# A change to a kernel

A Trainium2 kernel in raw Bass. Each change is traced through the code before it is run; then its result is given, and at the end why.

## The kernel

This version passes the check below. Parts that the changes do not touch are left out, as marked.

~~~python
import numpy as np
from contextlib import ExitStack
import concourse.bass as bass
from concourse import mybir
F32 = mybir.dt.float32
I32 = mybir.dt.int32
ALU = mybir.AluOpType
ACT = mybir.ActivationFunctionType
AX = mybir.AxisListType
P = 128
D = 128
H = 4
SUB = 4
TILE = P * SUB
# ... lines 15 to 20 stand in the diff
CH = P // H
HID = 256
HD = 64
# ... lines 24 to 31 left out
class Phase:
# ... lines 33 to 45 left out
    def sb(self, name, shape, dt=F32):
        return self.stack.enter_context(self.nc.sbuf_tensor(self.name + name, shape, dt))
    def ps(self, name, shape, dt=F32):
        return self.stack.enter_context(self.nc.psum_tensor(self.name + name, shape, dt))
    def sem(self, name):
        s = self.stack.enter_context(self.nc.semaphore(self.name + name))
        self.used.append(s)
        return s
    def sbs(self, name, shape, dt=F32, n=K):
        return [self.sb(f"{name}{k}", shape, dt) for k in range(n)]
    def sems(self, name, n=K):
        return [self.sem(f"{name}{k}") for k in range(n)]
# ... lines 58 to 61 left out
def edge_span(row, n, parts):
    return row[:, bass.ds(n * TILE, TILE)].to_broadcast([parts, TILE])
def broadcast_rows(sp, dst, src, done):
    sp.dma_start(dst, src.to_broadcast([P, dst.shape[1]])).then_inc(done, 16)
def wait_alone(eng, sem, value, own):
    eng.wait_ge(sem, value)
    eng.sem_inc(own, 1)
def gather(pool, out, table, index):
    return pool.indirect_dma_start(out=out, out_offset=None, in_=table,
                                   in_offset=bass.IndirectOffsetOnAxis(ap=index, axis=0))
# ... lines 72 to 79 left out
class Norm:
    def __init__(self, m, name, apart=False, ring=K):
# ... lines 82 to 85 left out
        self.stats_done, self.own, self.mv_done = (m.sem(f"{name}_{n}") for n in ("stats_done", "own", "mv_done"))
# ... lines 87 to 91 left out
    def moments(self, dve, k, done):
        dve.wait_ge(self.stats_done, done)
        dve.sem_inc(self.own, 1)
# ... lines 95 to 97 left out
    def root(self, act, k, done, eps):
# ... lines 99 to 103 left out
    def invert(self, dve, k, done):
# ... lines 105 to 118 left out
def past(eng, sem, value):
    if not isinstance(value, int) or value > 0:
        eng.wait_ge(sem, value)
# ... lines 122 to 167 left out
def gine_edges(nc, g):
    N, flat, F = g.NTE, g.EP // P, 2 * K
    fills = g.NP // (TILE * K)
    with Phase(nc, "gine_edges_") as m:
        idx = g.idx
# ... lines 173 to 176 left out
        hs, ea, rows = m.sbs("hs", [P, SUB, D], n=F), m.sbs("ea", [P, SUB, D], n=6), m.sbs("rows", [P, TILE])
        keep, sumT = m.sbs("keep", [P, TILE], n=4), m.sbs("sumT", [P, TILE], n=3)
        turned, msgT, back = ([m.ps(f"{n}{j}", [P, TILE]) for j in range(2)] for n in ("turned", "msgT", "back"))
        norm = Norm(m, "norm")
        src_in, dst_in, rows_in, steps, idx_made, keep_made, stored = (
            m.sem(n) for n in ("src_in", "dst_in", "rows_in", "steps", "idx_made", "keep_made", "stored"))
        ea_in, keep_in, own = m.sems("ea_in", 6), m.sems("keep_in", 4), m.sem("own")
# ... lines 184 to 187 left out
        h_made, turned_done, msgT_made, scanned, back_done, rows_made = (
            m.sem(n) for n in ("h_made", "turned_done", "msgT_made", "scanned", "back_done", "rows_made"))
        with nc.Block() as block:
# ... lines 191 to 212 left out
            def _(pool):
# ... lines 214 to 220 left out
                def place(n):
# ... lines 222 to 289 left out
            def _(act):
# ... lines 291 to 297 left out
                def relu(n):
# ... lines 299 to 306 left out
def gine_mlp(nc, g):
# ... lines 308 to 310 left out
    with Phase(nc, "gine_mlp_") as m:
# ... lines 312 to 317 left out
        turned, hid, y = ([m.ps(f"{n}{j}", [P, TILE]) for j in range(2)] for n in ("turned", "hid", "y"))
# ... lines 319 to 323 left out
        h_made, s_made, turned_done, sT_made, hid_done, hidT_made, y_done, yT_made, y_measured = (
            m.sem(n) for n in ("h_made", "s_made", "turned_done", "sT_made", "hid_done", "hidT_made", "y_done", "yT_made", "y_measured"))
        own, steps, y_root, mv_ready = m.sem("own"), m.sem("steps"), m.sem("y_root"), m.sem("mv_ready")
        with nc.Block() as block:
# ... lines 328 to 431 left out
            def _(act):
# ... lines 433 to 439 left out
                def copy_turned(k, i):
                    n = i * NB + k
                    act.wait_ge(turned_done, n + 1)
                    past(act, hid_done, n + 1 - RING)
                    act.activation(sT[k % RING][:, :], turned[k % 2][:, :], ACT.Copy).then_inc(sT_made, 1)
# ... lines 445 to 454 left out
def gine_finish(nc, g):
    nb = g.NTN // NB
    with Phase(nc, "gine_finish_") as m:
# ... lines 458 to 460 left out
        beta, beta_in, shifted_made, own = m.sb("beta", [P, SUB, D]), m.sem("beta_in"), m.sem("shifted_made"), m.sem("own")
        rows = [m.ps(f"rows{j}", [P, SUB, D]) for j in range(RING)]
        edge_row, edge_made = m.sb("edge_row", [P, g.NTE, 2, 16], I32), m.sem("edge_made")
        norm = Norm(m, "norm", apart=True)
        tile_in, out = m.sems("tile_in"), m.sems("out")
        cleared, ident_made, eps_set = (m.sem(n) for n in ("cleared", "ident_made", "eps_set"))
        bT_made, rows_done, x1_made, h1_made = (m.sem(n) for n in ("bT_made", "rows_done", "x1_made", "h1_made"))
        with nc.Block() as block:
# ... lines 469 to 487 left out
            def _(pool):
                make_identity(pool, ident, ident_made, cleared)
                pool.wait_ge(beta_in, 16 * SUB)
                def add_beta(k, i):
                    r, n = k % RING, i * NB + k
                    wait_alone(pool, x1_made, n + 1, own)
                    past(pool, out[r], 16 * turns(k, i))
                    pool.tensor_tensor(hx[r][:, :, 1, :], x1[r][:, :, :], beta[:, :, :], ALU.add).then_inc(shifted_made, 1)
                pool.iota(edge_row[:, :, :, :], pattern=[[TILE, g.NTE], [1, 2], [0, 16]], base=g.NP + 2, channel_multiplier=SUB).then_inc(edge_made, 1)
                for n in range(g.NTN):
                    add_beta(n % NB, n // NB)
                    if n == 0:
                        wait_alone(pool, edge_made, 1, own)
                    e, s = n // 2, n % 2
                    scatter_last(pool, g.POS[:, :], g.idx[:, e, 10 + s:11 + s], edge_row[:, e, s, :], g.NP - 1).then_inc(g.placed, 16)
                pool.wait_ge(g.placed, 32 * g.NTN)
# ... lines 504 to 532 left out
            def _(act):
                act.wait_ge(eps_set, 1)
                def batch_norm(k, i):
# ... lines 536 to 538 left out
                    act.activation(bT[r][:, :], yT[r][:, :], ACT.Identity, bias=g.bn_shift[:, :], scale=g.bn_scale[:, :]).then_inc(bT_made, 1)
# ... lines 540 to 548 left out
class Masks:
    def __init__(self, nc, name, stack, J):
        sb = lambda n, shape: stack.enter_context(nc.sbuf_tensor(f"{name}{n}", shape, F32))
# ... lines 552 to 555 left out
    def load(self, sp, g, done):
        for b, table in enumerate((g.KEEP, g.KEEPN)):
# ... lines 558 to 561 left out
    def make(self, dve, loaded, steps, lead_made, turned, row):
        dve.wait_ge(loaded, 8 * 16)
        for b in range(2):
            order = slice(None, None, -1) if b else slice(None)
            dve.tensor_tensor_scan(self.lead[b][:, order], self.keep[b][:, order], self.keep[b][:, order], 1.0, ALU.mult, ALU.mult).then_inc(lead_made, 1)
            dve.wait_ge(turned, b + 1)
            dve.tensor_copy(self.whole[:, b, :], row(b)).then_inc(steps, 1)
            dve.wait_ge(steps, b + 1)
            dve.tensor_scalar(self.wholecut[:, b, :], self.whole[:, b, :], -1.0, BIG, ALU.add, ALU.mult)
    def turn(self, pe, lead_made, ident, turned, row):
        for b in range(2):
            pe.wait_ge(lead_made, b + 1)
            pe.matmul(row(b), self.lead[b][:, self.end(b):self.end(b) + 1], ident[:, :], start=True, stop=True).then_inc(turned, 1)
def conv_logits(nc, g, layer):
    N = g.NTE
    spread = layer == 1
    tile = (lambda j: N - 1 - j) if spread else (lambda j: j)
    cols = lambda j: slice(tile(j) * TILE, (tile(j) + 1) * TILE)
    each, R, X, L, Q, S = 64 if spread else 128, 6 if spread else 5, 5, 3 if spread else 2, 2, 3
    node = lambda d: layer * N + d
    with Phase(nc, f"conv_logits{layer}_") as m:
        ident, att = m.sb("ident", [P, P]), m.sb("att", [D, H, 32])
        wl, wsum = m.sb("wl", [D, H * D]), m.sb("wsum", [D, H * D])
# ... lines 585 to 591 stand in the diff
        logit = [m.sbs(f"logit{j}_", [P, TILE], n=L) for j in range(2)]
        x2, h3, eps = m.sbs("x2", [P, SUB, D], n=X), m.sbs("h3", [P, SUB, D], n=Q), m.sb("eps", [P, 1])
        norm = Norm(m, "norm", ring=X)
        x2_in, x3_out, h3_out, h3_made, x3_made = m.sems("x2_in", X), m.sems("x3_out", X), m.sems("h3_out", Q), m.sem("h3_made"), m.sem("x3_made")
        hsT_ps, hdT_ps = m.ps("hsT_ps", [P, TILE]), m.ps("hdT_ps", [P, TILE])
# ... lines 597 to 602 stand in the diff
        mask_row = lambda b: dots[b][0:1, 0:P]
        masks_in, mask_steps, lead_made, lead_turned = (m.sem(n) for n in ("masks_in", "mask_steps", "lead_made", "lead_turned"))
        turned_done, hd_turned, hdT_made, diff_made, mean_step = (
            m.sem(n) for n in ("turned_done", "hd_turned", "hdT_made", "diff_made", "mean_step"))
        z_done, sloped_made = ([m.sem(f"{n}{j}") for j in range(2)] for n in ("z_done", "sloped_made"))
        leaky_made, dots_done, logit_made = ([m.sem(f"{n}{j}") for j in range(2)] for n in ("leaky_made", "dots_done", "logit_made"))
        with nc.Block() as block:
            @block.sync
            def _(sp):
# ... lines 612 to 615 left out
                sp.wait_ge(att_set, 1)
                with nc.allow_non_contiguous_dma("a column of each head"):
                    sp.dma_start(att[:, :, 0:1], att_in.rearrange("d (h o) -> d h o", o=1)).then_inc(weights_in, 16)
# ... lines 619 to 626 stand in the diff
                def store_logits(j):
                    for c in range(2):
                        sp.wait_ge(logit_made[c], j + 1)
# ... lines 630 to 638 left out
                sweep(N, [(0, load if spread else store_rows), (3, store_logits), (4, store_node), (0, load_x2)])
# ... lines 640 to 646 left out
                if not spread:
                    for r in range(R):
                        sp.wait_ge(hdx_out[r], 16 * len(range(r, N, R)))
            @block.gpsimd
            def _(pool):
                make_identity(pool, ident, ident_made, cleared)
                def add_mlp_row(d):
                    wait_alone(pool, h3_made, d + 1, own)
# ... lines 655 to 673 stand in the diff
                pe.wait_ge(weights_made, 1)
                g.masks.turn(pe, lead_made, ident, lead_turned, mask_row)
                def turn(j):
                    if spread:
                        pe.wait_ge(hd_in[j % 4], 16 * (j // 4 + 1))
                    else:
                        pe.wait_ge(rows_in[j % R], rows0[j % R] + each * (j // R + 1))
                    past(pe, diff_made, j)
                    for s in range(SUB):
                        last = pe.transpose(hdT_ps[:, s * P:(s + 1) * P], hd[j % 4][:, s, :] if spread else hdx[j % R][:, s, 0, :], ident[:, :])
                    if spread:
                        last.then_inc(hd_turned, 1)
                        pe.wait_ge(rows_in[j % R], rows0[j % R] + each * (j // R + 1))
                    for s in range(SUB):
                        last = pe.transpose(hsT_ps[:, s * P:(s + 1) * P], hs[j % R][:, s, :], ident[:, :])
                    last.then_inc(turned_done, 1)
                def z_self(j):
                    pe.wait_ge(hdT_made, j + 1)
                    for h in range(H):
                        past(pe, leaky_made[1], H * (j - 1) + h + 1)
                        pe.matmul(z[h][:, :], wsum[:, h * D:(h + 1) * D], hdT[j % 3][:, :],
# ... lines 695 to 714 left out
            def _(act):
                def copy_dst(j):
                    act.wait_ge(turned_done, j + 1)
                    past(act, z_done[0], H * (j - 2))
                    past(act, diff_made, j - 2)
                    act.activation(hdT[j % 3][:, :], hdT_ps[:, :], ACT.Copy).then_inc(hdT_made, 1)
                def slope(c):
                    def step(j):
                        for h in range(H):
# ... lines 724 to 726 left out
                            act.activation(sloped[(H * (2 * j + c) + h) % S][:, :], z[h][:, :], ACT.Copy, scale=SLOPE).then_inc(sloped_made[c], 1)
# ... lines 728 to 739 left out
                sweep(N, [(1, slope(0)), (2, normalize), (2, copy_dots(1))] + ([] if spread else [(0, copy_dst)]) +
                      [(0, lambda d: norm.root(act, d % X, d + 1, eps)), (1, slope(1)), (1, copy_dots(0))])
            @block.vector
            def _(dve):
                if spread:
                    dve.memset(hdT[2][:, 0:1], 0.0).then_inc(tail_set, 1)
# ... lines 746 to 762 left out
                dve.tensor_scalar(g.wmean[:, :], g.wmean[:, :], 1.0 / H, None, ALU.mult)
                g.masks.make(dve, masks_in, mask_steps, lead_made, lead_turned, mask_row)
# ... lines 765 to 776 stand in the diff
                    dve.wait_ge(hdT_made, j + 1)
                    dve.tensor_tensor(g.diffT[:, cols(j)], hsT_ps[:, :], hdT[j % 3][:, :],
                                      ALU.subtract).then_inc(diff_made, 1)
# ... lines 780 to 797 left out
                sweep(N, [(1, leak(0)), (0, node_moments)] + ([(0, spread_dst)] if spread else []) + [(0, diff), (1, leak(1))] +
                      [(1, lambda d: norm.scales(dve, d % X, d + 1))] + ([] if spread else [(2, add_mlp_row)]))
def edge_softmax(nc, g, layer, self_loops, share, spread=0):
    J = g.EP // CH
    with Phase(nc, f"edge_softmax{layer}_") as m:
# ... lines 803 to 808 left out
        loaded, cleared, ident_made, steps, turn_done, diff_done, exp_done, asked, alpha_made, alpha_out = (
            m.sem(n) for n in ("loaded", "cleared", "ident_made", "steps", "turn_done", "diff_done", "exp_done", "asked", "alpha_made", "alpha_out"))
# ... lines 811 to 813 left out
        with nc.Block() as block:
# ... lines 815 to 826 left out
            def _(dve):
                count, turned = [0], [0]
                def step(instruction):
                    count[0] += 1
                    instruction.then_inc(steps, 1)
                    dve.wait_ge(steps, count[0])
                def turn():
                    dve.sem_inc(asked, 1)
                    turned[0] += 1
                    dve.wait_ge(turn_done, turned[0])
# ... lines 837 to 892 left out
            def _(pe):
# ... lines 894 to 903 left out
                if spread:
# ... lines 905 to 910 left out
def conv_aggregate(nc, g, layer):
    N, final = g.NTE, layer == 1
    bias_in, gamma_in, beta_in = g.conv_norms[layer]
    flat = lambda t: t[:, :, :].rearrange("p a d -> p (a d)")
    with Phase(nc, f"conv_aggregate{layer}_") as m:
        ident, eps, nought, avg = m.sb("ident", [P, P]), m.sb("eps", [P, 1]), m.sb("nought", [P, 1]), m.sb("avg", [D, D])
        gamma, row, bias, centred = m.sb("gamma", [P, D]), m.sb("row", [P, TILE]), m.sb("bias", [D, 1]), m.sb("centred", [D, 1])
        keep, alpha, weighed = m.sbs("keep", [P, TILE], n=3), m.sbs("alpha", [P, H, TILE], n=3), m.sbs("weighed", [P, H, TILE], n=2)
        sumT, sumB, hdT = m.sbs("sumT", [P, TILE], n=2), m.sbs("sumB", [P, TILE], n=2), m.sbs("hdT", [P, TILE], n=2)
        hd, xd = m.sbs("hd", [P, SUB, D], n=3), m.sbs("xd", [P, SUB, D], n=3) if final else None
        base, scaled, res = m.sbs("base", [P, SUB, D], n=4), m.sbs("scaled", [P, SUB, D], n=2), m.sbs("res", [P, SUB, D], n=3)
# ... lines 922 to 928 stand in the diff
        norm = Norm(m, "norm", apart=True, ring=3) if final else None
        keep_in, alpha_in, hd_in, xd_in = m.sems("keep_in", 3), m.sems("alpha_in", 3), m.sems("hd_in", 3), m.sems("xd_in", 3)
        h_stored, x_stored, own = m.sems("h_stored", 2), m.sems("x_stored", 2), m.sem("own")
        cleared, ident_made, set_once, weights_in, mean_done, centred_made, pos_copied = (
            m.sem(n) for n in ("cleared", "ident_made", "set_once", "weights_in", "mean_done", "centred_made", "pos_copied"))
        weighed_made, part_done, scanned, sumB_made, hd_turned, hdT_made, o_done = (
            m.sem(n) for n in ("weighed_made", "part_done", "scanned", "sumB_made", "hd_turned", "hdT_made", "o_done"))
        squared, std_made, rstd_made, scaled_made, base_made, res_made, h_made, x_made, masked, inverted = (
            m.sem(n) for n in ("squared", "std_made", "rstd_made", "scaled_made", "base_made", "res_made", "h_made", "x_made", "masked", "inverted"))
        with nc.Block() as block:
            @block.sync
            def _(sp):
# ... lines 941 to 945 left out
                def load(n):
# ... lines 947 to 952 left out
                    sp.dma_start(hd[n % 3][:, :, :], node_rows(g.H2, g.NTN + n) if final else rows(0)).then_inc(hd_in[n % 3], 16)
# ... lines 954 to 956 left out
                    sp.dma_start(keep[n % 3][:, :], edge_span(g.KEEP, n, P)).then_inc(keep_in[n % 3], 16)
                def store(n):
                    sp.wait_ge(h_made, n + 1)
                    sp.dma_start(node_rows(g.H3 if final else g.H2, g.NTN + n), h_out[n % 2][:, :, :]).then_inc(h_stored[n % 2], 16)
# ... lines 961 to 969 left out
            def _(pool):
# ... lines 971 to 973 left out
                def await_weighed(n):
                    wait_alone(pool, weighed_made, H * (n + 1), own)
                def make_base(n):
                    past(pool, res_made, n - 3)
                    wait_alone(pool, hd_in[n % 3], 16 * (n // 3 + 1), own)
                    if final:
                        wait_alone(pool, xd_in[n % 3], 16 * (n // 3 + 1), own)
                    pool.tensor_tensor(flat(base[n % 4]), flat(hd[n % 3]), flat(xd[n % 3]) if final else row[:, :], ALU.add).then_inc(base_made, 1)
# ... lines 982 to 989 left out
                    pool.wait_ge(res_made, n + 1)
                    past(pool, x_stored[n % 2], 16 * (n // 2))
                    pool.tensor_tensor(flat(x_out[n % 2]), flat(res[n % 3]), row[:, :], ALU.add).then_inc(x_made, 1)
# ... lines 993 to 1003 stand in the diff
                pe.wait_ge(ident_made, 2)
                pe.wait_ge(weights_in, 16 * (2 + SUB))
                pe.matmul(hd_ps[0][:, 0:1], avg[:, :], bias[:, :], start=True, stop=True).then_inc(mean_done, 1)
# ... lines 1007 to 1013 left out
                def turn_dst(n):
                    pe.wait_ge(hd_in[n % 3], 16 * (n // 3 + 1))
                    past(pe, hdT_made, n + 1 - T)
                    for s in range(SUB):
                        last = pe.transpose(hd_ps[n % T][:, s * P:(s + 1) * P], hd[n % 3][:, s, :], ident[:, :])
                    last.then_inc(hd_turned, 1)
                def combine(n):
                    past(pe, scaled_made, n - 3)
                    pe.wait_ge(hdT_made, n + 1)
                    pe.wait_ge(sumB_made, n + 1)
                    for s in range(SUB):
                        pe.matmul(o[n % 4][:, s, :], sumB[n % 2][:, s * P:(s + 1) * P], ident[:, :], start=True, stop=False)
                        last = pe.matmul(o[n % 4][:, s, :], hdT[n % 2][:, s * P:(s + 1) * P], g.wmean[:, :], start=False, stop=True)
                    last.then_inc(o_done, 1)
                sweep(N, [(2, combine), (1, turn_dst), (0, project)])
            @block.scalar
            def _(act):
                act.wait_ge(set_once, 2)
                act.wait_ge(centred_made, 1)
                def copy_dst(n):
                    act.wait_ge(hd_turned, n + 1)
                    past(act, o_done, n - 1)
                    act.activation(hdT[n % 2][:, :], hd_ps[n % T][:, :], ACT.Copy).then_inc(hdT_made, 1)
# ... lines 1037 to 1040 left out
                def square(n):
                    act.wait_ge(o_done, n + 1)
# ... lines 1043 to 1046 left out
                def root(n):
                    act.wait_ge(squared, n + 1)
                    past(act, rstd_made, n - 1)
                    act.activation(std[n % 2][:, :], power[n % 2][:, :], ACT.Sqrt, bias=eps[:, :], scale=1.0 / D).then_inc(std_made, 1)
# ... lines 1051 to 1060 left out
                steps = [(2, square), (2, root), (1, copy_dst), (1, add_bias)]
# ... lines 1062 to 1067 left out
            def _(dve):
# ... lines 1069 to 1087 left out
                def scale(n):
# ... lines 1089 to 1111 left out
                sweep(N, [(3, scale), (0, weigh), (1, scan)] + ([(5, last_stats), (6, last_scales)] if final else []))
def conv_nodes(nc, g, layer, final):
    nb = g.NTN // NB
# ... lines 1115 to 1117 left out
    with Phase(nc, f"conv_nodes{layer}_") as m:
# ... lines 1119 to 1122 left out
        h = m.sbs("h", [P, SUB, D])
        x = m.sbs("x", [P, SUB, D]) if final else None
        hT = m.sbs("hT", [P, TILE], n=2)
        base, scaled = (m.sbs(n, [P, SUB, D]) for n in ("base", "scaled"))
# ... lines 1127 to 1137 stand in the diff
        cleared, ident_made, set_once, weights_in, bias_step, wmean_step = (
            m.sem(n) for n in ("cleared", "ident_made", "set_once", "weights_in", "bias_step", "wmean_step"))
        turned_done, hT_made, o_done, base_made = (m.sem(n) for n in ("turned_done", "hT_made", "o_done", "base_made"))
        squared, std_made, rstd_made = (m.sem(n) for n in ("squared", "std_made", "rstd_made"))
        scaled_made, sum_made, all_made = (m.sem(n) for n in ("scaled_made", "sum_made", "all_made"))
        own = m.sem("own")
# ... lines 1144 to 1146 left out
        with nc.Block() as block:
            @block.sync
            def _(sp):
# ... lines 1150 to 1160 left out
                def load(k, i):
                    r, n = k % RING, i * NB + k
                    rows = lambda c: g.HX[bass.ds(n * TILE, TILE), c, :].rearrange("(p a) d -> p a d", p=P)
                    sp.dma_start(h[r][:, :, :], node_rows(g.H2, n) if final else rows(0)).then_inc(tile_in[r], 16)
                    if final:
                        sp.dma_start(x[r][:, :, :], rows(1)).then_inc(tile_in[r], 16)
                def freed(k, i):
                    sp.wait_ge(base_made, i * NB + k + 1)
                    sp.wait_ge(o_done, i * NB + k + 1)
                def store(k, i):
                    r, n = k % RING, i * NB + k
                    sp.wait_ge(sum_made if final else all_made, n + 1)
                    sp.dma_start(node_rows(g.X2 if final else g.H2, n), res[r][:, :, :]).then_inc(out[r], 16)
# ... lines 1174 to 1177 left out
            def _(pool):
                make_identity(pool, ident, ident_made, cleared)
                pool.wait_ge(weights_in, 16 * n_weights)
                def make_base(k, i):
                    r, n = k % RING, i * NB + k
                    past(pool, sum_made, n + 1 - RING)
                    wait_alone(pool, tile_in[r], n_in * (turns(k, i) + 1), own)
# ... lines 1185 to 1197 stand in the diff
                pe.wait_ge(bias_step, 3)
                pe.wait_ge(wmean_step, 4)
                if final:
# ... lines 1201 to 1208 left out
                def turn(k, i):
                    r, n = k % RING, i * NB + k
                    pe.wait_ge(tile_in[r], n_in * (turns(k, i) + 1))
                    past(pe, hT_made, n - 1)
                    for a in range(SUB):
                        last = pe.transpose(turned[k % 2][:, a * P:(a + 1) * P], h[r][:, a, :], ident[:, :])
                    last.then_inc(turned_done, 1)
                def project(k, i):
# ... lines 1217 to 1223 left out
                    pe.wait_ge(hT_made, n + 1)
                    for a in range(SUB):
                        last = pe.matmul(o[:, a, :], hT[k % 2][:, a * P:(a + 1) * P], wmean[:, :],
                                         start=False, stop=True, skip_group_check=True)
                    last.then_inc(o_done, 1)
                sweep(g.NTN, [(lag, at(step)) for lag, step in [(0, turn), (1, project)]])
            @block.vector
            def _(dve):
# ... lines 1232 to 1246 left out
                if final:
                    dve.memset(square_ones[:, :], 1.0).then_inc(set_once, 1)
                    dve.wait_ge(set_once, 2)
                    for j in range(2):
# ... lines 1251 to 1261 stand in the diff
                def scale(k, i):
                    r, n = k % RING, i * NB + k
# ... lines 1264 to 1272 left out
                def finish(k, i):
                    r, n = k % RING, i * NB + k
# ... lines 1275 to 1281 stand in the diff
                act.wait_ge(set_once, 1)
                if final:
                    act.wait_ge(preloaded, 1)
                    act.activation(bias_rows[:, :], flat(o_ps[0]), ACT.Copy).then_inc(preloaded, 1)
                    act.wait_ge(preloaded, 2)
                def preload(k, i):
# ... lines 1288 to 1290 left out
                def copy_turned(k, i):
                    n = i * NB + k
                    act.wait_ge(turned_done, n + 1)
                    past(act, o_done, n - 1)
                    act.activation(hT[k % 2][:, :], turned[k % 2][:, :], ACT.Copy).then_inc(hT_made, 1)
                def square(k, i):
                    r, n = k % RING, i * NB + k
                    act.wait_ge(o_done, n + 1)
# ... lines 1299 to 1302 left out
                def root(k, i):
# ... lines 1304 to 1306 left out
                    act.activation(std[r][:, :], power[r][:, :], ACT.Sqrt, bias=eps[:, :], scale=1.0 / D).then_inc(std_made, 1)
                def relu(k, i):
                    r, n = k % RING, i * NB + k
# ... lines 1310 to 1316 stand in the diff
    flat = lambda t: t[:, :, :].rearrange("p a d -> p (a d)")
    with Phase(nc, "gat_logits_") as m:
        ident, eps = m.sb("ident", [P, P]), m.sb("eps", [P, 1])
        a_rows, product, wa = m.sb("a_rows", [P, 2, HID]), m.sb("product", [D, 2, HID]), m.sb("wa", [D, 2, H])
        hs, hd, hdT = m.sbs("hs", [P, SUB, D]), m.sbs("hd", [P, SUB, D], n=4), m.sbs("hdT", [P, TILE], n=2)
        logit, logit_dst = m.sbs("logit", [H, TILE], n=2), m.sbs("logit_dst", [H, TILE], n=2)
        x3, h4, total = m.sbs("x3", [P, SUB, D], n=8), m.sbs("h4", [P, SUB, D], n=4), m.sbs("total", [P, SUB, D], n=4)
        hsT_ps, hdT_ps = ([m.ps(f"{n}{j}", [P, TILE]) for j in range(2)] for n in ("hsT_ps", "hdT_ps"))
        e_ps, d_ps = [m.ps(f"e_ps{j}", [H, TILE]) for j in range(2)], m.ps("d_ps", [H, TILE])
        norm = Norm(m, "norm")
        rows_in, rows0 = g.gathered, g.begin(g.gathered, 64, N, 7)
        hd_in = m.sems("hd_in", 4)
        x_in, h4_out, total_out, logit_out, own = m.sems("x_in", 8), m.sems("h4_out", 4), m.sems("total_out", 4), m.sems("logit_out", 2), m.sem("own")
        cleared, ident_made, weights_in, product_made, weights_made, eps_set = (
            m.sem(n) for n in ("cleared", "ident_made", "weights_in", "product_made", "weights_made", "eps_set"))
        turned_done, hdT_made, hsT_made, e_done, d_done, logit_dst_made, logit_made = (
            m.sem(n) for n in ("turned_done", "hdT_made", "hsT_made", "e_done", "d_done", "logit_dst_made", "logit_made"))
# ... lines 1334 to 1336 left out
        with nc.Block() as block:
            @block.sync
            def _(sp):
# ... lines 1340 to 1346 left out
                def load_dst(n):
                    past(sp, turned_done, n - 3)
                    sp.dma_start(hd[n % 4][:, :, :], node_rows(g.H3, M + n)).then_inc(hd_in[n % 4], 16)
# ... lines 1350 to 1369 left out
            def _(pool):
                make_identity(pool, ident, ident_made, cleared)
                for n in range(N):
                    if n >= 7:
                        wait_alone(pool, turned_done, n - 6, own)
                    for s in range(SUB):
                        gather(pool, hs[n % 7][:, s, :], g.H3[:, :], g.idx[:, n, 12 + s:13 + s]).then_inc(rows_in[n % 7], 16)
            @block.tensor
            def _(pe):
# ... lines 1379 to 1381 left out
                def turn(n):
                    pe.wait_ge(rows_in[n % 7], rows0[n % 7] + 64 * (n // 7 + 1))
                    pe.wait_ge(hd_in[n % 4], 16 * (n // 4 + 1))
# ... lines 1385 to 1390 left out
                    last.then_inc(turned_done, 1)
                def score(n):
                    pe.wait_ge(hdT_made, n + 1)
# ... lines 1394 to 1396 left out
                    pe.matmul(d_ps[:, :], wa[:, 1, :], hdT[n % 2][:, :], start=True, stop=True).then_inc(d_done, 1)
# ... lines 1398 to 1402 left out
            def _(act):
                act.wait_ge(eps_set, 1)
                def copy_dst(n):
                    act.wait_ge(turned_done, n + 1)
                    past(act, d_done, n - 1)
                    act.activation(hdT[n % 2][:, :], hdT_ps[n % 2][:, :], ACT.Copy).then_inc(hdT_made, 1)
# ... lines 1409 to 1422 left out
            def _(dve):
# ... lines 1424 to 1431 left out
                def copy_src(n):
                    dve.wait_ge(turned_done, n + 1)
# ... lines 1434 to 1451 left out
def gat_aggregate(nc, g):
    N = g.NTE
    flat = lambda t: t[:, :, :].rearrange("p a d -> p (a d)")
    with Phase(nc, "gat_aggregate_") as m:
# ... lines 1456 to 1464 left out
        xd_in = m.sems("xd_in", 5)
        alpha_in, keep_in, weights_in = m.sems("alpha_in", 4), m.sems("keep_in", 4), m.sem("weights_in")
        h4_out, base_out = m.sems("h4_out", 4), m.sems("base_out", 3)
        cleared, ident_made, tail_set, eps_set = (m.sem(n) for n in ("cleared", "ident_made", "tail_set", "eps_set"))
        y_done, part_made, scanned, headsT_made, hid_done, hidT_made, o_done = (
            m.sem(n) for n in ("y_done", "part_made", "scanned", "headsT_made", "hid_done", "hidT_made", "o_done"))
        x3_made, h4_made, base_made = (m.sem(n) for n in ("x3_made", "h4_made", "base_made"))
        with nc.Block() as block:
# ... lines 1473 to 1545 left out
            def _(dve):
# ... lines 1547 to 1563 left out
                def add(n):
                    dve.wait_ge(o_done, n + 1)
# ... lines 1566 to 1578 left out
def mean_edges(nc, g):
    N = g.NTE
    table, col = g.H4, 12
    with Phase(nc, "mean_edges_") as m:
        F = 2 * K
        hs, sumT, rows = m.sbs("hs", [P, SUB, D], n=F), m.sbs("sumT", [P, TILE], n=3), m.sbs("rows", [P, SUB, D], n=7)
        keep, base = m.sbs("keep", [P, TILE], n=4), m.sbs("base", [P, SUB, D], n=6)
        two, counts, half = m.ps("two", [1, TILE]), m.sbs("counts", [1, TILE], n=2), m.sbs("half", [P, SUB], n=2)
        turned, back, counts_ps = ([m.ps(f"{n}{j}", [P, TILE]) for j in range(2)] for n in ("turned", "back", "counts_ps"))
        ident, cleared, ident_made = m.sb("ident", [P, P]), m.sem("cleared"), m.sem("ident_made")
        hs_in, hs0 = g.fetched, lambda n: 64 * len(range(n % F, N, F))
        placed, placed0 = g.scattered, g.start(g.scattered, 64 * N // 7)
        keep_in, base_in, set_once, own = m.sems("keep_in", 4), m.sems("base_in", 6), m.sem("set_once"), m.sem("own")
        turned_done, scanned, counted, half_made, back_done, rows_made = (
            m.sem(n) for n in ("turned_done", "scanned", "counted", "half_made", "back_done", "rows_made"))
        with nc.Block() as block:
            @block.sync
            def _(sp):
                def load(n):
                    past(sp, scanned, 2 * (n - 3))
                    sp.dma_start(keep[n % 4][:, :], edge_span(g.KEEP, n, P)).then_inc(keep_in[n % 4], 16)
# ... lines 1600 to 1603 left out
            def _(pool):
                make_identity(pool, ident, ident_made, cleared)
                def fetch(n):
                    if n >= F:
                        wait_alone(pool, turned_done, n - F + 1, own)
                    for s in range(SUB):
                        gather(pool, hs[n % F][:, s, :], table[:, :], g.idx[:, n, col + s:col + s + 1]).then_inc(hs_in[n % F], 16)
                def place(n):
                    wait_alone(pool, rows_made, n + 1, own)
                    for s in range(SUB):
                        scatter_last(pool, g.out[:, :], g.idx[:, n, 8 + s:9 + s], rows[n % 7][:, s, :], g.NP - 1).then_inc(placed[n % 7], 16)
                sweep(N, [(-9, fetch), (0, place)])
                for r in range(7):
                    pool.wait_ge(placed[r], placed0 + 64 * N // 7)
            @block.tensor
            def _(pe):
                pe.wait_ge(ident_made, 1)
                def turn(n):
# ... lines 1622 to 1625 left out
                    last.then_inc(turned_done, 1)
# ... lines 1627 to 1638 left out
            def _(dve):
# ... lines 1640 to 1643 left out
                def scan(n):
                    dve.wait_ge(keep_in[n % 4], 16 * (n // 4 + 1))
                    dve.wait_ge(turned_done, n + 1)
# ... lines 1647 to 1653 left out
                def finish(n):
# ... lines 1655 to 1659 left out
                    past(dve, placed[n % 7], placed0 + 64 * (n // 7) if n >= 7 else 0)
# ... lines 1661 to 1664 left out
                sweep(N, [(0, scan), (1, finish)])
class Graph:
    def start(self, sems, count):
        before = self.counted.get(id(sems), 0)
        self.counted[id(sems)] = before + count
        return before
    def begin(self, sems, each, tiles, ring):
        before = self.rings.get(id(sems), [0] * len(sems))
        self.rings[id(sems)] = [b + each * len(range(r, tiles, ring)) * (r < ring) for r, b in enumerate(before)]
        return before
def build(nc, g, phases=99):
    g.NTN, g.NTE = g.NP // TILE, g.EP // TILE
    dram = lambda name, shape, dt=F32: nc.dram_tensor(name, shape, dt).ap()
    g.AGG, g.HX, g.HDX = dram("AGG", (g.NP, D)), dram("HX", (g.NP, 2, D)), dram("HDX", (g.EP, 2, D))
    g.H2, g.H3, g.X2, g.X3, g.XE = (dram(n, (rows, D)) for n, rows in (
        ("H2", g.NP + g.EP), ("H3", g.NP + g.EP), ("X2", g.NP), ("X3", g.NP), ("XE", g.EP)))
    g.H4, g.BASE, g.POS = dram("H4", (g.NP + g.EP, D)), dram("BASE", (g.EP, D)), dram("POS", (g.NP, 16), I32)
    g.KEEP, g.KEEPN = dram("KEEP", (1, g.EP)), dram("KEEPN", (1, g.EP))
    g.YT = dram("YT", (g.NTN, P, TILE))
    g.LOGIT = [dram("LOGIT_SELF", (H, g.EP)), dram("LOGIT_EDGE", (H, g.EP))]
    g.ALPHA = dram("ALPHA", (H, g.EP))
# ... lines 1686 to 1695 stand in the diff
                 convolutions,
                 attention, mean_edges]
        for step in steps[:phases]:
            step(nc, g)
def attention(nc, g):
    with nc.sbuf_tensor("srcT", [D, g.EP], F32) as g.srcT, nc.sbuf_tensor("wn", [D, HID], F32) as g.wn:
# ... lines 1702 to 1706 left out
def convolutions(nc, g):
    with ExitStack() as kept:
        keep = lambda name, shape: kept.enter_context(nc.sbuf_tensor(name, shape, F32))
# ... lines 1710 to 1714 left out
def convolution(nc, g, layer):
    with ExitStack() as kept:
        keep = lambda name, shape: kept.enter_context(nc.sbuf_tensor(f"conv{layer}_{name}", shape, F32))
# ... lines 1718 to 1749 left out
    before, after = np.append(np.int32(-1), dst[:-1]), np.append(dst[1:], np.int32(-1))
# ... lines 1751 to 1760 left out
    g.N, g.NP, g.EP = sizes
# ... lines 1762 to 1781 left out
~~~

## The check

Each version is built for the chip and then run in the instruction-level simulator with its race detector on. The run must end, and the outputs must be finite and agree with the reference within bounds. A version can fail by a data race, a semaphore race, a deadlock, NaN or inf, wrong values, a read of memory that it has not written, or a refusal by the build. The simulator fills memory that was never written with NaN and refuses most reads of bytes that still belong to an earlier tile. The race detector takes semaphore waits and drains, with what follows from them, as order. Queue order serves between TensorE's matmuls and transposes, except in the row-tile case below; on another engine it does not order a compute instruction's write after an earlier compute instruction's read, whatever the distance. It also counts as data races, when nothing orders them, two engines on one PSUM bank and 32-partition quadrant, reads included; two matmuls from different row tiles of one tiling mode into one bank and quadrant; and two Pool instructions in which different Q7 cores both read or both write the same 16 partitions, the cores being counted from each operand's start partition. A wait on an engine's compute instruction covers its earlier compute instructions. Most reads of SBUF or PSUM bytes last written under another tensor's name are refused, padding included.

## Change 1, to the kernel above

~~~diff
--- before.py
+++ after.py
@@ -15,6 +15,8 @@
 K = 7
 RING = 7
 NB = 2 * RING
+EARLY = 15
+SEEN = EARLY + 1
 EPS = 1e-5
 SLOPE = 0.2
 BIG = 1e30
@@ -585,7 +587,7 @@
         mean = m.sb("mean", [D, H])
         hs, hdT = m.sbs("hs", [P, SUB, D], n=R), m.sbs("hdT", [P, TILE], n=3)
         if spread:
-            hd, keepn, hd_in, keepn_in = m.sbs("hd", [P, SUB, D], n=4), m.sbs("keepn", [P, TILE], n=4), m.sems("hd_in", 4), m.sems("keepn_in", 4)
+            hd, keepn, hd_in, keepn_in = m.sbs("hd", [P, SUB, D], n=4), m.sbs("keepn", [P, TILE], n=3), m.sems("hd_in", 4), m.sems("keepn_in", 3)
         else:
             hdx, hdx_out = m.sbs("hdx", [P, SUB, 2, D], n=R), m.sems("hdx_out", R)
         sloped, leaky = m.sbs("sloped", [P, TILE], n=S), m.sbs("leaky", [P, TILE], n=2 * H)
@@ -597,6 +599,8 @@
         z = [m.ps(f"z{h}", [P, TILE]) for h in range(H)]
         dots = [m.ps(f"dots{j}", [P, TILE]) for j in range(2)]
         rows_in, rows0, own = g.gathered, g.begin(g.gathered, each, N, R), m.sem("own")
+        if spread:
+            pos, seen, place_kept = m.sb("pos", [P, SEEN, SUB // 2, 16], I32), g.seen, m.sem("place_kept")
         logit_out = [m.sems(f"logit_out{j}_", L) for j in range(2)]
         cleared, ident_made, weights_in, att_set, weights_made, tail_set, eps_set = (
             m.sem(n) for n in ("cleared", "ident_made", "weights_in", "att_set", "weights_made", "tail_set", "eps_set"))
@@ -619,8 +623,8 @@
                 def load(j):
                     past(sp, hd_turned, j - 3)
                     sp.dma_start(hd[j % 4][:, :, :], node_rows(g.H2, g.NTN + tile(j))).then_inc(hd_in[j % 4], 16)
-                    past(sp, hdT_made, j - 3)
-                    sp.dma_start(keepn[j % 4][:, :], edge_span(g.KEEPN, tile(j), P)).then_inc(keepn_in[j % 4], 16)
+                    past(sp, hdT_made, j - 2)
+                    sp.dma_start(keepn[j % 3][:, :], edge_span(g.KEEPN, tile(j), P)).then_inc(keepn_in[j % 3], 16)
                 def store_rows(j):
                     sp.wait_ge(rows_in[j % R], rows0[j % R] + each * (j // R + 1))
                     sp.dma_start(g.HDX[j * TILE:(j + 1) * TILE, :, :].rearrange("(p a) t d -> p a t d", p=P), hdx[j % R][:, :, :, :]).then_inc(hdx_out[j % R], 16)
@@ -655,19 +659,34 @@
                     for a in range(SUB):
                         last = pool.tensor_tensor(x2[d % X][:, a, :], x2[d % X][:, a, :], g.mlp_row[:, :], ALU.add)
                     last.then_inc(x3_made, 1)
+                def look_up(j):
+                    for s in range(SUB // 2):
+                        gather(pool, pos[:, j % SEEN, s, :], g.POS[:, :], g.idx[:, tile(j), 2 + s:3 + s]).then_inc(seen[j % SEEN], 16)
+                def keep_place(j):
+                    pool.tensor_copy(g.idx[:, tile(j):tile(j) + 1, 14:16], pos[:, j % SEEN:j % SEEN + 1, :, 0]).then_inc(place_kept, 1)
                 def fetch(j):
                     if j >= R:
                         wait_alone(pool, turned_done, j - R + 1, own)
                         if not spread:
                             wait_alone(pool, hdx_out[j % R], 16 * (j // R), own)
+                    late = spread and j >= EARLY
+                    if spread and j + EARLY < N:
+                        look_up(j + EARLY)
+                    if late:
+                        wait_alone(pool, seen[j % SEEN], 32 * (j // SEEN + 1) - (32 if j % SEEN < EARLY else 0), own)
                     for s in range(SUB):
                         if spread:
-                            gather(pool, hs[j % R][:, s, :], g.H2[:, :], g.idx[:, tile(j), 12 + s:13 + s]).then_inc(rows_in[j % R], 16)
+                            place = pos[:, j % SEEN, s - SUB // 2, 0:1] if late and s >= SUB // 2 else g.idx[:, tile(j), 12 + s:13 + s]
+                            gather(pool, hs[j % R][:, s, :], g.H2[:, :], place).then_inc(rows_in[j % R], 16)
                         else:
                             gather(pool, hdx[j % R][:, s, :, :].rearrange("p t d -> p (t d)"), g.HX.rearrange("n t d -> n (t d)"),
                                    g.idx[:, j, 4 + s:5 + s]).then_inc(rows_in[j % R], 16)
                             gather(pool, hs[j % R][:, s, :], g.HX.rearrange("n t d -> (n t) d"), g.idx[:, j, 12 + s:13 + s]).then_inc(rows_in[j % R], 16)
+                    if late:
+                        keep_place(j)
                 sweep(N, [(1 - R, fetch)] + ([(2, add_mlp_row)] if spread else []))
+                if spread:
+                    pool.wait_ge(place_kept, N - EARLY)
             @block.tensor
             def _(pe):
                 pe.wait_ge(ident_made, 1)
@@ -765,12 +784,12 @@
                 if spread:
                     dve.wait_ge(tail_set, 1)
                 def spread_dst(j):
-                    dve.wait_ge(keepn_in[j % 4], 16 * (j // 4 + 1))
+                    dve.wait_ge(keepn_in[j % 3], 16 * (j // 3 + 1))
                     dve.wait_ge(hd_turned, j + 1)
                     past(dve, z_done[0], H * (j - 2))
                     past(dve, diff_made, j - 2)
                     past(dve, hdT_made, j)
-                    dve.tensor_tensor_scan(hdT[j % 3][:, ::-1], keepn[j % 4][:, ::-1], hdT_ps[:, ::-1], hdT[(j - 1) % 3][:, 0:1],
+                    dve.tensor_tensor_scan(hdT[j % 3][:, ::-1], keepn[j % 3][:, ::-1], hdT_ps[:, ::-1], hdT[(j - 1) % 3][:, 0:1],
                                            ALU.mult, ALU.add).then_inc(hdT_made, 1)
                 def diff(j):
                     dve.wait_ge(turned_done, j + 1)
@@ -922,7 +941,7 @@
         h_out, x_out = m.sbs("h_out", [P, SUB, D], n=2), m.sbs("x_out", [P, SUB, D], n=2) if final else None
         squares = m.sb("squares", [P, SUB, D])
         power, std, rstd = (m.sbs(n, [P, SUB], n=2) for n in ("power", "std", "rstd"))
-        pos = None if final else m.sb("pos", [P, N, SUB // 2, 16], I32)
+        pos = None if final else m.sb("pos", [P, N + EARLY, SUB // 2, 16], I32)
         T = 1 if final else 2
         part, hd_ps = ([m.ps(f"{n}{j}", [P, TILE]) for j in range(k)] for n, k in (("part", 2), ("hd_ps", T)))
         o = [m.ps(f"o{j}", [P, SUB, D]) for j in range(4)]
@@ -993,11 +1012,15 @@
                 def look_up(n):
                     for s in range(SUB // 2):
                         gather(pool, pos[:, n, s, :], g.POS[:, :], g.idx[:, n, s:s + 1]).then_inc(g.looked, 16)
+                    if n % 3 == 0 and n // 3 < EARLY:
+                        e = N - EARLY + n // 3
+                        for s in range(SUB // 2):
+                            gather(pool, pos[:, N + n // 3, s, :], g.POS[:, :], g.idx[:, e, 2 + s:3 + s]).then_inc(g.looked, 16)
                 sweep(N, [(0, await_weighed), (4, add_base), (0, make_base), (5, add_row) if final else (0, look_up)])
                 if not final:
-                    wait_alone(pool, g.looked, 16 * (g.NTN + 2 * N), own)
-                    pool.tensor_copy(g.idx[:, :, 12:14], pos[:, :, :, 0]).then_inc(pos_copied, 1)
-                    pool.tensor_copy(g.idx[:, :, 14:16], g.idx[:, :, 16:18]).then_inc(pos_copied, 1)
+                    wait_alone(pool, g.looked, 16 * 2 * (N + EARLY), own)
+                    pool.tensor_copy(g.idx[:, :, 12:14], pos[:, 0:N, :, 0]).then_inc(pos_copied, 1)
+                    pool.tensor_copy(g.idx[:, N - EARLY:N, 14:16], pos[:, N:N + EARLY, :, 0]).then_inc(pos_copied, 1)
                     pool.wait_ge(pos_copied, 2)
             @block.tensor
             def _(pe):
@@ -1127,11 +1150,9 @@
         res = scaled if final else m.sbs("res", [P, SUB, D])
         squares = m.sbs("squares", [P, SUB, D])
         power, std, rstd = (m.sbs(n, [P, SUB]) for n in ("power", "std", "rstd"))
-        pos = None if final else m.sb("pos", [P, g.NTE, 2, 16], I32)
         if final:
             square_ones, b1, relu_b1, w2 = m.sb("square_ones", [P, P]), m.sb("b1", [P, 2]), m.sb("relu_b1", [P, 2, P]), m.sb("w2", [P, 2, D])
         relu_made, c_done, row_made = (m.sem(n) for n in ("relu_made", "c_done", "row_made"))
-        pos_copied = m.sem("pos_copied")
         turned = [m.ps(f"turned{j}", [P, TILE]) for j in range(2)]
         o_ps = [m.ps(f"o_ps{j}", [P, SUB, D]) for j in range(4)]
         tile_in, out = m.sems("tile_in"), m.sems("out")
@@ -1185,13 +1206,6 @@
                     pool.tensor_tensor(flat(base[r]), flat(h[r]), flat(x[r]) if final else beta[:, :], ALU.add).then_inc(base_made, 1)
                 for n in range(g.NTN):
                     make_base(n % NB, n // NB)
-                    if not final:
-                        e, s = n // 2, n % 2
-                        gather(pool, pos[:, e, s, :], g.POS[:, :], g.idx[:, e, 2 + s:3 + s]).then_inc(g.looked, 16)
-                if not final:
-                    wait_alone(pool, g.looked, 16 * g.NTN, own)
-                    pool.tensor_copy(g.idx[:, :, 16:18], pos[:, :, :, 0]).then_inc(pos_copied, 1)
-                    pool.wait_ge(pos_copied, 1)
             @block.tensor
             def _(pe):
                 pe.wait_ge(ident_made, 1)
@@ -1251,11 +1265,6 @@
                         dve.tensor_scalar(relu_b1[:, j, :], square_ones[:, :], b1[:, j:j + 1], 0.0, ALU.mult, ALU.max).then_inc(relu_made, 1)
                     dve.wait_ge(c_done, 1)
                     dve.tensor_tensor(g.mlp_row[:, :], o_ps[3][:, 0, :], g.mlp_row[:, :], ALU.add).then_inc(row_made, 1)
-                def copy_turned(k, i):
-                    n = i * NB + k
-                    dve.wait_ge(turned_done, n + 1)
-                    past(dve, o_done, n - 1)
-                    dve.tensor_copy(hT[k % 2][:, :], turned[k % 2][:, :]).then_inc(hT_made, 1)
                 def invert(k, i):
                     dve.wait_ge(std_made, i * NB + k + 1)
                     dve.reciprocal(rstd[k % RING][:, :], std[k % RING][:, :]).then_inc(rstd_made, 1)
@@ -1275,7 +1284,7 @@
                     dve.wait_ge(base_made, n + 1)
                     dve.wait_ge(scaled_made, n + 1)
                     dve.tensor_tensor(flat(scaled[r]), flat(scaled[r]), flat(base[r]), ALU.add).then_inc(sum_made, 1)
-                steps = ([] if final else [(0, copy_turned)]) + [(2, invert), (2, scale), (3, finish)]
+                steps = [(2, invert), (2, scale), (3, finish)]
                 sweep(g.NTN, [(lag, at(step)) for lag, step in steps])
             @block.scalar
             def _(act):
@@ -1310,7 +1319,7 @@
                     act.wait_ge(sum_made, n + 1)
                     past(act, out[r], 16 * turns(k, i))
                     act.activation(res[r][:, :, :], scaled[r][:, :, :], ACT.Relu).then_inc(all_made, 1)
-                steps = ([(0, preload), (0, copy_turned)] if final else []) + [(1, square), (1, root)] + ([] if final else [(4, relu)])
+                steps = ([(0, preload)] if final else []) + [(0, copy_turned), (1, square), (1, root)] + ([] if final else [(4, relu)])
                 sweep(g.NTN, [(lag, at(step)) for lag, step in steps])
 def gat_logits(nc, g):
     N, M = g.NTE, g.NTN
@@ -1686,10 +1695,10 @@
     with ExitStack() as kept:
         sems = lambda name, n: [kept.enter_context(nc.semaphore(f"{name}{k}")) for k in range(n)]
         g.gathered, g.scattered, g.fetched = sems("gathered", K), sems("scattered", K), sems("fetched", 2 * K)
-        g.placed, g.looked = sems("placed", 1)[0], sems("looked", 1)[0]
+        g.placed, g.looked, g.seen = sems("placed", 1)[0], sems("looked", 1)[0], sems("seen", SEEN)
         g.counted, g.rings = {}, {}
         keep = lambda name, shape: kept.enter_context(nc.sbuf_tensor(name, shape, F32))
-        g.idx = kept.enter_context(nc.sbuf_tensor("idx", [P, g.NTE, 18], I32))
+        g.idx = kept.enter_context(nc.sbuf_tensor("idx", [P, g.NTE, 16], I32))
         g.last = kept.enter_context(nc.sbuf_tensor("last", [P, g.NTE, SUB], F32))
         g.bn_scale, g.bn_shift = keep("bn_scale", [D, 1]), keep("bn_shift", [D, 1])
         steps = [gine_edges, gine_mlp, gine_finish,
~~~

### Trace

1. Hunks in order.
   - Constants `EARLY = 15`, `SEEN = 16`.
   - conv_logits: `keepn` and `keepn_in` go from 4 slots to 3. New `pos` is [P,16,2,16] I32; `seen` is 16 global semaphores; `place_kept` is new. `load` waits `hdT_made` at j-2.
   - The Pool stream gains `look_up`, `keep_place`, a `seen` wait, a choice of index, and a final wait.
   - `spread_dst` uses j % 3.
   - conv_aggregate: `pos` grows by 15 tiles. Extra gathers run every third n. The `looked` total and the copies change.
   - conv_nodes: `pos`, `pos_copied` and the gathers go. `copy_turned` moves from DVE to ACT for the non-final layer.
   - build: `g.seen` is added, and `idx` shrinks from 18 columns to 16.

2. Does a 3-slot `keepn` hold? `load(3)` writes slot 0 after `past(sp, hdT_made, 1)`, so scan 0 is complete. `load(4)` waits for 2. In general, j-2 completions cover tile j-3, the slot's last reader. For the DVE, tile 3 waits `keepn_in[0]` at 16 * 2 = 32. The increment toward 48 comes from `load(6)`, behind `hdT_made` 4, hence after that wait. The scan's operand and the wait both use j % 3. Nothing is wrong here.

3. Space in conv_logits: `pos` is 16 * 2 * 16 * 4 = 2048 bytes, and the lost `keepn` slot is TILE * 4 = 2048 bytes. `idx` shrinks by 8 bytes a tile. The net does not grow. In conv_aggregate `pos` grows by 15 * 128 = 1920 bytes, less 8N from `idx`. Its full total cannot be formed from the printed lines, and the growth is small.

4. Are the extra lookups in conv_aggregate counted correctly? They run at n = 0, 3, ..., 42, for e = N-15 to N-1, two gathers each. All 15 happen when N is at least 43. N is not printed; `placed0 + 64 * N // 7` suits a multiple of 7, which allows 49. The wait is 16 * 2 * (N + 15), from 2N plus 30 gathers. Removing the conv_nodes gathers removes their share of `looked`, and the old 16 * NTN disappears from the total too. The count agrees for such N.

5. Are the copied shapes and bytes right? `pos[:, 0:N, :, 0]` is [P,N,2] into `idx[:, :, 12:14]`. `pos[:, N:N+15, :, 0]` is [P,15,2] into `idx[:, N-15:N, 14:16]`. All source elements used were written by the gathers and waited for. The old route, POS by columns 2:4 to 16:18 to 14:16, gives the same values. `pos_copied` reaches 2, as waited. POS is finished under `pool.wait_ge(g.placed, 32 * g.NTN)`.

6. Which tiles does layer 1 take from `idx`? `tile(j) = N-1-j`, so j = 0 to 14 gives tiles N-1 to N-15, exactly the prepared ones. For j >= 15 the `place` choice uses `pos` for s = 2, 3 and columns 12:14 for s = 0, 1. No printed layer-1 gather reads a stale 14:16 column.

7. `seen` values. `fetch(0)` looks up 15, slot 15. `fetch(1)` looks up 16, slot 0. At j = 15 the wait is 32 * 1 - 0 = 32. At j = 16, slot 0, 32 * 2 - 32 = 32. At j = 31, slot 15, 64. Each lookup gives 32, so these match. The second use of slot 15 is issued in `fetch(16)`, after Pool has passed the wait of `fetch(15)`, so different increments cannot meet one wait. At the tail, `j + EARLY < N` stops the lookups.

8. Who may still be reading a `pos` slot when it is refilled? `fetch(16)` runs `look_up(31)`, which writes slot 31 % 16 = 15. `fetch(15)` ended with two gathers taking offsets from `pos[:, 15, ...]` and then `keep_place(15)`, a Pool `tensor_copy` reading `pos[:, 15:16, :, 0]`. Is a completion wait between them? `fetch(16)` begins with `wait_alone(pool, turned_done, 10, own)`, which covers PE through tile 9. It reaches the row gathers of tile 9, not those of tile 15.

9. Other candidates for that order. `keep_place` increments `place_kept`, but the only wait on it is `pool.wait_ge(place_kept, N - EARLY)` after the sweep. The `seen` wait of `fetch(16)` concerns slot 0 and stands after `look_up(31)`. `add_mlp_row` may lie between the fetches and waits `h3_made`; that is an older node, and nothing printed makes it depend on `keep_place(15)`. `sem_inc(own, 1)` is no drain.

10. Does the Pool queue itself close it? Under the check, Pool's queue order does not order the write of `look_up(31)` after the earlier read of `keep_place(15)`. The Trainium skill's GPSIMD reference says completion gates only what waits on the instruction's semaphore and that cores move on separately. So a gather's DMA write into slot 15 and the copy's read of it have no semaphore order. The same holds at every later trip: for j = 32, `look_up(47)` overwrites slot 15 after tile 31. With N = 49 the refills run through `look_up(48)` in `fetch(33)`.

11. The opposite direction is sound: `keep_place(j)` reads after the `seen` wait in its own fetch. Its write goes to columns 14:16, while late gathers read columns 12:14 and lookups read 2:4. The final `place_kept` wait covers N-15 copies before later phases. Int32 copies of small row numbers are exact, all operands are SBUF, and partitions start at zero.

12. conv_nodes: does moving `copy_turned` to ACT stall it? At step t ACT does copy(t), square(t-1), root(t-1), relu(t-4). copy(t) needs `turned_done` t+1 and `o_done` t-1; PE's turn(t) needs `hT_made` t-1 and project(t-1) needs copy(t-1). relu(t-4) needs finish(t-4) on DVE, fed by roots already issued. No cycle appears in the printed waits. ACT reads `turned[k % 2]`, and PE rewrites it after `past(pe, hT_made, n - 1)`, so the bank alternation is guarded. The hidden parts of scale and project are not judged.

13. Weighing: counts, shapes and values agree for N of at least 43. The one unclosed place is the reuse of a `pos` slot one trip after its last reader, with `place_kept` waited only at the end. If the detector credits Pool issue order to a DMA that follows a Pool read, the version would pass. By the stated rules the reuse is unordered, so the forecast is a data race on `pos` in layer 1's conv_logits, first possible at `look_up(31)`.

Verdict before the run: it fails with a data race (chance of passing: 41 in 100).

### Result

The version failed with a data race.

~~~text
RaceCondition: Single-core race (core 0)
WRITE(conv_logits1_pos) without proper synchronization with prior op READ(conv_logits1_pos) that updates gathered3 to 1456, but this WRITE only waited on gathered3 >= 1408. The current op is SDMA packets on SWDGE queue 0 (qPoolDynamic) engines 0,1,2,3,4,5,6,7,8,9,10,11,12,13,14,15 (#1204 on engine 0).
Prior Instruction I-32725 :  PL DMACopy out=[dt.float32@conv_logits1_hs3_set+256:[[512, 128], [1, 128]]] in=[dt.float32@H2_set:[[128, 75264], [1, 128]], dt.int32@conv_logits1_pos_set+480:[[512, 128], [1, 1]], R[Pool_last_index_32723]] queue=qPoolDynamic mode=Copy oob_is_err=True cce_op=AluOpType.bypass single_packet=False ant_dge_precooked=False  update:S[gathered3]+=16
Current Instruction I-32740 :  PL DMACopy out=[dt.int32@conv_logits1_pos_set+480:[[512, 128], [1, 16]]] in=[dt.int32@POS_set:[[16, 50176], [1, 16]], dt.int32@idx_set+274:[[784, 128], [1, 1]], R[Pool_last_index_32738]] queue=qPoolDynamic mode=Copy oob_is_err=True cce_op=AluOpType.bypass single_packet=False ant_dge_precooked=False  update:S[seen15]+=16
~~~

## Trying a fix

Step 8 found it. The 1456 belongs to tile 15's s = 2 gather into `hs3`: base 1280 plus 128 + 48. The 1408 reaches tile 9 only. `look_up(31)` overwrites offset 480, slot 15. A refill needs both tile 15's row gathers and `keep_place(15)` finished.

~~~diff
--- before.py
+++ after.py
@@ -671,6 +671,9 @@
                             wait_alone(pool, hdx_out[j % R], 16 * (j // R), own)
                     late = spread and j >= EARLY
-                    if spread and j + EARLY < N:
-                        look_up(j + EARLY)
+                    ahead = j + SEEN - R
+                    if spread and EARLY <= ahead < N:
+                        if ahead >= SEEN + EARLY:
+                            wait_alone(pool, place_kept, ahead - SEEN - EARLY + 1, own)
+                        look_up(ahead)
                     if late:
                         wait_alone(pool, seen[j % SEEN], 32 * (j // SEEN + 1) - (32 if j % SEEN < EARLY else 0), own)
~~~

With R = 6, `fetch(21)` issues `look_up(31)` after `turned_done` 16, which covers tile 15's row gathers, and after `place_kept` 1, which covers its copy. Lookups run once each from `fetch(5)` to `fetch(38)` for N = 49, so the `seen` counts stay. No slot, byte or semaphore is added. Both waits are on work issued earlier or already required, so no deadlock is expected. The risk is a later fault the first one hid. Chance of passing: 86 in 100.

The patched version passed the check.

The run confirms that no refill of `pos` races and that no other fault showed; the patched version was not run on a chip. The patch cures the fault: each refill follows the row gathers and the copy that read its slot, with exact counts. It gives up five tiles of lookahead, ten instead of 15, and leaves the change whole. The `place_kept` wait was not tested alone. The printed lines show no other place to mend.

## Why change 1 failed

The deciding rule is the check's: the race detector takes semaphore waits and drains, with what follows from them, as order, so a refill of a `pos` slot needs a completion wait or an explicit drain that covers all readers of its slot.

Before the change nothing was refilled: each lookup had its own place in a `pos` that held all tiles, and layer 1 took its offsets from `g.idx`.

On a chip it is unclear (not run). The Trainium skill's DMA page has Q7 cores compute indirect descriptors.

The trace in hindsight. The forecast was right. Steps 8 to 10 decided it. The row of 784 = 49 * 16 in the message confirms N = 49, so step 4's doubt is settled. Step 8 named both readers; the message names the row gather's offset read, while step 10 argued from the copy's read, an unordered reader too that the message does not report. The patched version waits for both. Steps 3 and 12 rested partly on left-out lines, and the passing run does not test every part. Step 8 has one false count: with `R` = 6, `fetch(16)` waits `turned_done` for 16 - 6 + 1 = 11, which covers tile 10, not 10 and tile 9. Tile 15 stays uncovered either way, so its conclusion stands.

To carry over. When a ring of gathered indices is refilled on the Pool queue, check that a completion wait covers every reader of the slot, including a gather that takes its offsets there, before the refill is issued.
